# Four-layer graph attention network with residuals and a thresholded third layer

A Trainium2 kernel in raw Bass, and a series of changes to it. Each change is traced through the code, then its result is given.

The kernel first streams the integer adjacency matrix in, turns it into 0/1 values on the vector engine, and packs it into 16-bit words with matmuls. In the same pass it normalises, transposes and projects the input rows for layer 0. It then makes five sweeps over 16 groups of 512 rows: for each group the vector engine unpacks masks and writes 64 `q` tiles through a ring of 8, and the tensor engine multiplies them with `vals` into one of two PSUM accumulators. The vector engine turns a finished accumulator into new rows while the next group is swept, the scalar engine does exponentials, row copies and normalisation, and `sp` moves the rows of `x` in and out. All engines are ordered by named semaphores with running counts.

## The inputs

The reference program's inputs, by name, type and shape:

~~~text
x: float32 [8192, 128]
adj: int32 [8192, 8192]
L0_gnn_W: float32 [128, 128]
L0_gnn_a: float32 [256, 1]
L1_gnn_W: float32 [128, 128]
L1_gnn_a: float32 [256, 1]
L2_gnn_W: float32 [128, 128]
L2_gnn_a: float32 [256, 1]
L3_gnn_W: float32 [128, 128]
L3_gnn_a: float32 [256, 1]
~~~

## The kernel

This version passes the check below.

~~~python
from contextlib import ExitStack
import numpy as np
import concourse.bass as bass
from concourse import mybir
P = 128
F = 128
N = 8192
BLOCKS = 4
W = P * BLOCKS
GROUPS = N // W
KT = N // P
CHUNKS = 4
JC = KT // CHUNKS
WORDS = W // 16
RING = 8
AJ = 4
PIECES = KT // AJ
ADJ_RING = 4
VRING = 2
ONE = 0x4000
MASK_VALUE = 2.0
ALPHA = 0.2
EPS = 1e-5
THR = 1e-4
BIG = 2.0 ** 60
LN_SHIFT = 43
F32 = mybir.dt.float32
BF16 = mybir.dt.bfloat16
U16 = mybir.dt.uint16
I32 = mybir.dt.int32
ALU = mybir.AluOpType
ACT = mybir.ActivationFunctionType
AX = mybir.AxisListType
RMAX = bass.bass_isa.ReduceOp.max
SWEEPS = [(0, "full"), (1, "full"), (2, "count"), (2, "kept"), (3, "full")]
class Group:
    def __init__(self, half, parity):
        self.half, self.parity = half, parity
        self.value = half * 2 + parity
def every_group(eng, body, tail):
    body(Group(0, 0), None, True)
    with eng.Fori(0, GROUPS // 2 - 1) as p:
        body(Group(p, 1), Group(p, 0), True)
        body(Group(p + 1, 0), Group(p, 1), True)
    body(Group(GROUPS // 2 - 1, 1), Group(GROUPS // 2 - 1, 0), False)
    tail(Group(GROUPS // 2 - 1, 1))
class Chain:
    def __init__(self, eng, sem):
        self.eng, self.sem, self.base, self.n = eng, sem, 0, 0
    def at(self, base):
        self.base, self.n = base, 0
    def __call__(self, ins):
        self.n += 1
        ins.then_inc(self.sem, 1)
        self.eng.wait_ge(self.sem, self.base + self.n)
def build(nc, x, adj, ws, avs, out):
    x_rows = x.rearrange("(g q p) f -> g p q f", q=BLOCKS, p=P)
    out_rows = out.rearrange("(g q p) f -> g p q f", q=BLOCKS, p=P)
    xs = nc.dram_tensor("x_between_layers", (N, F), F32).ap()
    xs_rows = xs.rearrange("(g q p) f -> g p q f", q=BLOCKS, p=P)
    adj_pieces = adj.rearrange("(g q p) (k c) -> g k p q c", q=BLOCKS, p=P, c=AJ * P)
    with ExitStack() as ctx:
        def sb(name, shape, dt):
            return ctx.enter_context(nc.sbuf_tensor(name, shape, dt))
        def ps(name, shape):
            return ctx.enter_context(nc.psum_tensor(name, shape, F32))
        def sem(name):
            return ctx.enter_context(nc.semaphore(name))
        bits = sb("bits", [P, GROUPS, KT, WORDS], U16)
        vals = sb("vals", [P, KT, F + 1], F32)
        wh = sb("wh", [P, KT, F], F32)
        mask = sb("mask", [P, 2, JC, W], U16)
        q = sb("q", [P, RING, W], F32)
        rrow = sb("rrow", [P, 2, W], F32)
        taurow = sb("taurow", [P, 2, W], F32)
        keep = sb("keep", [P, VRING, 2, W], BF16)
        diag = sb("diag", [P, BLOCKS, P], F32)
        xin = sb("xin", [P, BLOCKS, F], F32)
        xnew = sb("xnew", [P, BLOCKS, F], F32)
        e = sb("e", [P, BLOCKS, F], F32)
        hT = sb("hT", [P, BLOCKS, F], F32)
        w_sb = sb("w_sb", [P, 4, F], F32)
        a_sb = sb("a_sb", [P, 4, 2], F32)
        wa = sb("wa", [P, 4, 2], F32)
        ident = sb("ident", [P, P], F32)
        ones = sb("ones", [P, P], F32)
        nth = sb("nth", [P, P], F32)
        packer = sb("packer", [P, BLOCKS, WORDS], BF16)
        mean = sb("mean", [P, F], F32)
        s = sb("s", [P, 2, KT], F32)
        smax = sb("smax", [P, 1], F32)
        S = sb("S", [P, 1], F32)
        shift = sb("shift", [P, 2], F32)
        R = sb("R", [P, KT], F32)
        D = sb("D", [P, KT], F32)
        r = sb("r", [P, KT], F32)
        tau = sb("tau", [P, KT], F32)
        t1 = sb("t1", [P, KT], F32)
        t2 = sb("t2", [P, KT], F32)
        sbig = sb("sbig", [P, KT], F32)
        valid = sb("valid", [P, KT], F32)
        validb = sb("validb", [P, KT], BF16)
        den = sb("den", [P, KT], F32)
        cnt = sb("cnt", [P, KT], F32)
        kappa = sb("kappa", [P, KT], F32)
        den4 = sb("den4", [P, BLOCKS], F32)
        none4 = sb("none4", [P, BLOCKS], F32)
        rec4 = sb("rec4", [P, BLOCKS], F32)
        stats = sb("stats", [P, BLOCKS, 6], F32)
        mean2 = sb("mean2", [P, BLOCKS], F32)
        ve = sb("ve", [P, BLOCKS], F32)
        sd = sb("sd", [P, BLOCKS], F32)
        rs = sb("rs", [P, BLOCKS], F32)
        rt = sb("rt", [P, BLOCKS], F32)
        nm = sb("nm", [P, BLOCKS], F32)
        acc = [ps(f"acc{k}", [P, 2, 512]) for k in range(2)]
        ps_bc = ps("ps_bc", [P, 512])
        ps_tr = ps("ps_tr", [P, 512])
        ps_wh = ps("ps_wh", [P, 512])
        ps_s = ps("ps_s", [P, 512])
        o, h, wT = xnew, e, hT
        adj_int = mask[:, :, :, :].rearrange("p a b c -> p (a b c)").bitcast(I32).rearrange(
            "p (n q c) -> p n q c", n=ADJ_RING, q=BLOCKS)
        adj_bf = q[:, :, :].rearrange("p a b -> p (a b)").bitcast(BF16).rearrange(
            "p (n q c) -> p n q c", n=ADJ_RING, q=BLOCKS)
        mask_bf = mask[:, :, :, :].rearrange("p a b c -> p (a b c)").bitcast(BF16).rearrange(
            "p (a b c) -> p a b c", a=2, b=JC)
        pack_bank = [acc[k // 2][:, k % 2, :] for k in range(4)]
        consts_ready = sem("consts_ready")
        weights_in = sem("weights_in")
        wT_done = sem("wT_done")
        wT_copied = sem("wT_copied")
        wa_done = sem("wa_done")
        wa_copied = sem("wa_copied")
        adj_in = [sem(f"adj_in{k}") for k in range(ADJ_RING)]
        adj_binary = sem("adj_binary")
        adj_packed = sem("adj_packed")
        bits_ready = sem("bits_ready")
        mask_ready = sem("mask_ready")
        q_ready = sem("q_ready")
        q_used = sem("q_used")
        acc_free = sem("acc_free")
        diag_ready = sem("diag_ready")
        row_done = sem("row_done")
        row_ready = sem("row_ready")
        keep_ready = sem("keep_ready")
        keep_used = sem("keep_used")
        mask_kept = sem("mask_kept")
        var_ready = [sem(f"var_ready{k}") for k in range(4)]
        sd_ready = [sem(f"sd_ready{k}") for k in range(4)]
        norm_ready = [sem(f"norm_ready{k}") for k in range(4)]
        h_ready = [sem(f"h_ready{k}") for k in range(4)]
        tr_done = [sem(f"tr_done{k}") for k in range(4)]
        hT_ready = [sem(f"hT_ready{k}") for k in range(4)]
        wh_done = [sem(f"wh_done{k}") for k in range(4)]
        wh_ready = [sem(f"wh_ready{k}") for k in range(4)]
        ln_chain = [sem(f"ln_chain{k}") for k in range(4)]
        out_chain = [sem(f"out_chain{k}") for k in range(5)]
        elu_arg = [sem(f"elu_arg{k}") for k in range(4)]
        elu_exp = [sem(f"elu_exp{k}") for k in range(4)]
        x_new = [sem(f"x_new{k}") for k in range(4)]
        x_in = [[sem(f"x_in{k}_{b}") for b in range(2)] for k in range(5)]
        x_out = [[sem(f"x_out{k}_{b}") for b in range(2)] for k in range(4)]
        smax_ready = sem("smax_ready")
        S_ready = sem("S_ready")
        mean_done = sem("mean_done")
        shift_ready = sem("shift_ready")
        exps_ready = sem("exps_ready")
        vals_ready = sem("vals_ready")
        edge_chain = sem("edge_chain")
        log_arg = sem("log_arg")
        log_ready = sem("log_ready")
        rows_of = [1, 1, 1, 2, 1]
        rows_before = [sum(rows_of[:k]) * GROUPS for k in range(5)]
        mean_index = {0: 0, 1: 1, 3: 2}
        CONSTS = 5 + 16
        block = ctx.enter_context(nc.Block())
        @block.sync
        def _(sp):
            for k in range(4):
                sp.dma_start(w_sb[:, k, :], ws[k]).then_inc(weights_in, 16)
                for c in range(2):
                    sp.dma_start(a_sb[:, k, c:c + 1], avs[k][c * F:(c + 1) * F, :]).then_inc(weights_in, 16)
            def load_rows(k, src, g):
                sp.dma_start(xin[:, :, :], src[g.value]).then_inc(x_in[k][g.parity], 16)
            def pieces(g):
                for k in range(PIECES):
                    if k == 3:
                        sp.wait_ge(h_ready[0], g.value)
                        load_rows(4, x_rows, g)
                    slot = k % ADJ_RING
                    sp.wait_ge(adj_binary, g.value * PIECES + (k + 1 - ADJ_RING))
                    sp.dma_start(adj_int[:, slot, :, :], adj_pieces[g.value, k]).then_inc(adj_in[slot], 16)
            def pieces_first():
                g = Group(0, 0)
                load_rows(4, x_rows, g)
                for k in range(PIECES):
                    slot = k % ADJ_RING
                    if k >= ADJ_RING:
                        sp.wait_ge(adj_binary, k + 1 - ADJ_RING)
                    sp.dma_start(adj_int[:, slot, :, :], adj_pieces[0, k]).then_inc(adj_in[slot], 16)
            pieces_first()
            pieces(Group(0, 1))
            with sp.Fori(1, GROUPS // 2) as p:
                pieces(Group(p, 0))
                pieces(Group(p, 1))
            for k in range(4):
                src = x_rows if k == 0 else xs_rows
                dst = out_rows if k == 3 else xs_rows
                if k == 0:
                    sp.wait_ge(h_ready[0], GROUPS)
                load_rows(k, src, Group(0, 0))
                def store(g, load_next):
                    sp.wait_ge(x_new[k], g.value + 1)
                    sp.dma_start(dst[g.value], xnew[:, :, :]).then_inc(x_out[k][g.parity], 16)
                    if load_next:
                        load_rows(k, src, Group(g.half + g.parity, 1 - g.parity))
                with sp.Fori(0, GROUPS // 2 - 1) as p:
                    store(Group(p, 0), True)
                    store(Group(p, 1), True)
                store(Group(GROUPS // 2 - 1, 0), True)
                store(Group(GROUPS // 2 - 1, 1), False)
                for b in range(2):
                    sp.wait_ge(x_out[k][b], 16 * (GROUPS // 2))
        @block.gpsimd
        def _(pool):
            nc.gpsimd.memset(ident[:, :], 0.0).then_inc(consts_ready, 1)
            nc.gpsimd.memset(packer[:, :, :], 0.0).then_inc(consts_ready, 1)
            nc.gpsimd.memset(ones[:, :], 1.0).then_inc(consts_ready, 1)
            nc.gpsimd.memset(nth[:, :], 1.0 / N).then_inc(consts_ready, 1)
            pool.wait_ge(consts_ready, 4)
            nc.gpsimd.affine_select(out=ident[:, :], in_=ident[:, :], compare_op=ALU.not_equal, fill=1.0,
                                    base=0, pattern=[[-1, P]], channel_multiplier=1).then_inc(consts_ready, 1)
            step = 5
            for b in range(BLOCKS):
                for m in range(4):
                    nc.gpsimd.affine_select(out=packer[:, b, :], in_=packer[:, b, :], compare_op=ALU.not_equal,
                                            fill=float(2 ** (4 * b + m)), base=-WORDS * m,
                                            pattern=[[-1, WORDS]], channel_multiplier=1).then_inc(consts_ready, 1)
                    step += 1
                    pool.wait_ge(consts_ready, step)
            for k in range(4):
                pool.wait_ge(smax_ready, k + 1)
                nc.gpsimd.partition_all_reduce(S[:, :], smax[:, :], P, RMAX).then_inc(S_ready, 1)
        @block.vector
        def _(dve):
            edge = Chain(dve, edge_chain)
            LN_STEPS = 9
            def stats_of(k, xt, g):
                ln = Chain(dve, ln_chain[k])
                ln.at(g.value * LN_STEPS)
                for b in range(BLOCKS):
                    last = nc.vector.bn_stats(stats[:, b, :], xt[:, b, :])
                ln(last)
                nc.vector.tensor_tensor(mean2[:, :], stats[:, :, 1], stats[:, :, 4], ALU.add)
                nc.vector.tensor_tensor(ve[:, :], stats[:, :, 2], stats[:, :, 5], ALU.add)
                ln(nc.vector.tensor_tensor(rt[:, :], stats[:, :, 1], stats[:, :, 4], ALU.subtract))
                ln(nc.vector.tensor_tensor(rt[:, :], rt[:, :], rt[:, :], ALU.mult))
                ln(nc.vector.scalar_tensor_tensor(ve[:, :], rt[:, :], F / 4.0, ve[:, :], ALU.mult, ALU.add))
                nc.vector.tensor_scalar(ve[:, :], ve[:, :], 1.0 / F, EPS, ALU.mult, ALU.add)\
                    .then_inc(var_ready[k], 1)
            def scales_of(k, g):
                ln = Chain(dve, ln_chain[k])
                ln.at(g.value * LN_STEPS + 4)
                dve.wait_ge(sd_ready[k], g.value + 1)
                ln(nc.vector.reciprocal(rs[:, :], sd[:, :]))
                ln(nc.vector.tensor_tensor(rt[:, :], rs[:, :], rs[:, :], ALU.mult))
                ln(nc.vector.tensor_tensor(rt[:, :], rt[:, :], ve[:, :], ALU.mult))
                ln(nc.vector.tensor_scalar(rt[:, :], rt[:, :], -0.5, 1.5, ALU.mult, ALU.add))
                ln(nc.vector.tensor_tensor(rs[:, :], rs[:, :], rt[:, :], ALU.mult))
                assert ln.n == LN_STEPS - 4
                nc.vector.scalar_tensor_tensor(nm[:, :], mean2[:, :], -0.5, rs[:, :], ALU.mult, ALU.mult)\
                    .then_inc(norm_ready[k], 1)
            dve.wait_ge(consts_ready, CONSTS)
            def binary(g, first):
                for k in range(PIECES):
                    slot = k % ADJ_RING
                    dve.wait_ge(adj_in[slot], (g.value * (PIECES // ADJ_RING) + (k // ADJ_RING + 1)) * 16)
                    if not first or k >= ADJ_RING:
                        dve.wait_ge(adj_packed, g.value * PIECES + (k + 1 - ADJ_RING))
                    nc.vector.tensor_scalar(adj_bf[:, slot, :, :], adj_int[:, slot, :, :], 0, None, ALU.is_gt)\
                        .then_inc(adj_binary, 1)
                    if k == 4:
                        dve.wait_ge(x_in[4][g.parity], g.half * 16 + 16)
                        stats_of(0, xin[:, :, :], g)
                    if k == 8:
                        scales_of(0, g)
            binary(Group(0, 0), True)
            binary(Group(0, 1), False)
            with dve.Fori(1, GROUPS // 2) as p:
                binary(Group(p, 0), False)
                binary(Group(p, 1), False)
            dve.wait_ge(adj_packed, GROUPS * PIECES)
            def diagonal(sw, g, n):
                if n < rows_of[sw]:
                    col = [r, tau][n]
                    before = rows_of[sw] * g.value + (rows_before[sw] + n)
                    if not isinstance(before, int) or before > 0:
                        dve.wait_ge(row_done, before)
                    for b in range(BLOCKS):
                        last = nc.vector.tensor_scalar(diag[:, b, :], ident[:, :],
                                                       col[:, bass.ds(g.value * BLOCKS + b, 1)], None, ALU.mult)
                    last.then_inc(diag_ready, 1)
            def start_of_layer(k):
                dve.wait_ge(wh_ready[k], GROUPS)
                nc.vector.tensor_reduce(smax[:, :], s[:, 1, :], AX.X, ALU.max).then_inc(smax_ready, 1)
                if k == 2:
                    edge(nc.vector.tensor_reduce(t1[:, :], wh[:, :, :], AX.X, ALU.add))
                    edge(nc.vector.tensor_scalar(valid[:, :], t1[:, :], 0.0, None, ALU.not_equal))
                    edge(nc.vector.tensor_copy(validb[:, :], valid[:, :]))
                    nc.vector.tensor_scalar(sbig[:, :], s[:, 1, :], BIG, None, ALU.mult)
                dve.wait_ge(S_ready, k + 1)
                nc.vector.tensor_scalar(shift[:, 0:1], S[:, :], ALPHA - 1.0, None, ALU.mult)
                nc.vector.tensor_scalar(shift[:, 1:2], S[:, :], -ALPHA, None, ALU.mult)
                nc.vector.tensor_scalar(t2[:, :], s[:, 0, :], S[:, 0:1], 0.0, ALU.add, ALU.max)\
                    .then_inc(shift_ready, 1)
                dve.wait_ge(exps_ready, k + 1)
                if k == 2:
                    edge(nc.vector.tensor_tensor(D[:, :], D[:, :], valid[:, :], ALU.mult))
                diagonal([0, 1, 2, 4][k], Group(0, 0), 0)
                nc.vector.tensor_copy(vals[:, :, F], D[:, :])
                for c in range(CHUNKS):
                    t = slice(c * JC, (c + 1) * JC)
                    nc.vector.tensor_tensor(vals[:, t, 0:F], wh[:, t, :],
                                            D[:, t].rearrange("p (t o) -> p t o", o=1).broadcast_to([P, JC, F]),
                                            ALU.mult).then_inc(vals_ready, 1)
                if k != 2:
                    dve.wait_ge(mean_done, mean_index[k] + 1)
                    edge(nc.vector.tensor_copy(mean[:, :], ps_s[:, 128:128 + F]))
            def thresholds():
                edge(nc.vector.tensor_scalar(t1[:, :], den[:, :], THR / MASK_VALUE * 2.0 ** LN_SHIFT,
                                             2.0 ** -60, ALU.mult, ALU.max))
                nc.vector.tensor_scalar(t2[:, :], s[:, 0, :], S[:, 0:1], None, ALU.add).then_inc(log_arg, 1)
                dve.wait_ge(log_ready, 1)
                edge(nc.vector.scalar_tensor_tensor(t2[:, :], t2[:, :], ALPHA, t2[:, :], ALU.mult, ALU.max))
                edge(nc.vector.scalar_tensor_tensor(t1[:, :], t1[:, :], -LN_SHIFT * float(np.log(2.0)), t2[:, :],
                                                    ALU.add, ALU.add))
                edge(nc.vector.scalar_tensor_tensor(t1[:, :], t1[:, :], 1.0 / ALPHA, t1[:, :], ALU.mult, ALU.min))
                edge(nc.vector.tensor_tensor(tau[:, :], t1[:, :], s[:, 0, :], ALU.subtract))
                edge(nc.vector.tensor_scalar(t1[:, :], den[:, :], 0.0, None, ALU.is_equal))
                edge(nc.vector.tensor_tensor(t1[:, :], t1[:, :], den[:, :], ALU.add))
                edge(nc.vector.reciprocal(t1[:, :], t1[:, :]))
                edge(nc.vector.scalar_tensor_tensor(kappa[:, :], cnt[:, :], 1.0 / MASK_VALUE, t1[:, :],
                                                    ALU.mult, ALU.mult))
            def column(t, i):
                return t[:, i:i + 1]
            def chunk(sw, g, c):
                kind = SWEEPS[sw][1]
                done = (g.value + sw * GROUPS) * KT + c * JC
                buf = c % 2
                if kind == "count":
                    if not isinstance(done, int) or done >= 2 * JC:
                        dve.wait_ge(q_used, done - JC)
                for b in range(16):
                    op, amount = (ALU.logical_shift_left, 14 - b) if b <= 14 else (ALU.logical_shift_right, 1)
                    last = nc.vector.tensor_scalar(
                        mask[:, buf, :, b * WORDS:(b + 1) * WORDS],
                        bits[:, g.value, c * JC:(c + 1) * JC, :], amount, ONE, op, ALU.bitwise_and)
                last.then_inc(mask_ready, 1)
                dve.wait_ge(mask_ready, (g.value + sw * GROUPS) * CHUNKS + (c + 1))
                for j in range(JC):
                    if kind == "kept" and j % 2 == 0:
                        t = g.value * (KT // 2) + (c * JC + j) // 2
                        dve.wait_ge(keep_ready, t + 1)
                        pair = mask_bf[:, buf, j:j + 2, :]
                        nc.vector.tensor_tensor(pair, pair, keep[:, ((c * JC + j) // 2) % VRING, :, :], ALU.min)\
                            .then_inc(mask_kept, 1)
                        dve.wait_ge(mask_kept, t + 1)
                    tile = done + j
                    if not isinstance(tile, int) or tile >= RING:
                        dve.wait_ge(q_used, tile + (1 - RING))
                    nc.vector.scalar_tensor_tensor(
                        q[:, j % RING, :], rrow[:, g.parity, :], column(R, c * JC + j), mask_bf[:, buf, j, :],
                        ALU.max, ALU.mult).then_inc(q_ready, 1)
            OUT_STEPS = {"full": 5, "count": 1, "kept": 2}
            def outputs(sw, g):
                k, kind = SWEEPS[sw]
                a = acc[g.parity]
                chain = Chain(dve, out_chain[sw])
                chain.at(g.value * OUT_STEPS[kind])
                dve.wait_ge(q_used, (g.value + (sw * GROUPS + 1)) * KT)
                cols = bass.ds(g.value * BLOCKS, BLOCKS)
                if kind == "count":
                    chain(nc.vector.tensor_copy(den[:, cols], a[:, 0, 0:BLOCKS]))
                    nc.vector.tensor_copy(cnt[:, cols], a[:, 0, BLOCKS:2 * BLOCKS]).then_inc(acc_free, 1)
                    dve.wait_ge(acc_free, g.value + (sw * GROUPS + 1))
                    return
                wait_xnew_free(k, g)
                dve.wait_ge(x_in[k][g.parity], g.half * 16 + 16)
                num = a[:, :, 0:2 * (F + 1)].rearrange("p a (b f) -> p a b f", b=2)[:, :, :, 0:F]
                o4 = o[:, :, :].rearrange("p (a b) f -> p a b f", a=2)
                if kind == "full":
                    dens = a[:, :, F:2 * (F + 1):F + 1]
                    d22 = den4[:, :].rearrange("p (a b) -> p a b", a=2)
                    chain(nc.vector.tensor_copy(d22, dens))
                    chain(nc.vector.tensor_scalar(none4[:, :], den4[:, :], 0.0, None, ALU.is_equal))
                    chain(nc.vector.tensor_tensor(den4[:, :], den4[:, :], none4[:, :], ALU.add))
                    chain(nc.vector.reciprocal(rec4[:, :], den4[:, :]))
                    scale = rec4[:, :]
                else:
                    chain(nc.vector.tensor_copy(rec4[:, :], kappa[:, cols]))
                    scale = rec4[:, :]
                scale = scale.rearrange("p (a b o) -> p a b o", a=2, o=1).broadcast_to([P, 2, 2, F])
                ins = nc.vector.tensor_tensor(o4, num, scale, ALU.mult)
                ins.then_inc(acc_free, 1)
                dve.wait_ge(acc_free, g.value + (sw * GROUPS + 1))
                if kind == "full":
                    for b in range(BLOCKS):
                        last = nc.vector.scalar_tensor_tensor(o[:, b, :], mean[:, :], none4[:, b:b + 1], o[:, b, :],
                                                              ALU.mult, ALU.add)
                    chain(last)
                else:
                    chain(nc.vector.tensor_tensor(o[:, :, :], o[:, :, :], wh[:, cols, :], ALU.add))
                if k == 0:
                    nc.vector.tensor_tensor(xnew[:, :, :], xin[:, :, :], o[:, :, :], ALU.add)\
                        .then_inc(x_new[k], 1)
                else:
                    nc.vector.tensor_scalar(e[:, :, :], o[:, :, :], 0.0, None, ALU.min).then_inc(elu_arg[k], 1)
            def wait_xnew_free(k, g):
                if isinstance(g.value, int) and g.value == 0:
                    return
                dve.wait_ge(x_out[k][1 - g.parity], (g.half + g.parity) * 16)
            def new_rows(sw, g):
                k, kind = SWEEPS[sw]
                if kind == "count":
                    return
                xn = xnew[:, :, :]
                if k > 0:
                    nc.vector.scalar_tensor_tensor(o[:, :, :], o[:, :, :], 0.0, xin[:, :, :],
                                                   ALU.max, ALU.add).then_inc(elu_arg[k], 1)
                    dve.wait_ge(elu_arg[k], g.value * 2 + 2)
                    dve.wait_ge(elu_exp[k], g.value + 1)
                    nc.vector.scalar_tensor_tensor(xn, e[:, :, :], -1.0, o[:, :, :], ALU.add, ALU.add)\
                        .then_inc(x_new[k], 1)
                dve.wait_ge(x_new[k], g.value + 1)
                if k < 3:
                    stats_of(k + 1, xn, g)
            def rows_scaled(sw, g):
                k, kind = SWEEPS[sw]
                if kind != "count" and k < 3:
                    scales_of(k + 1, g)
            def body(sw):
                def group(g, before, more):
                    n = rows_of[sw] * g.value + (rows_before[sw] + rows_of[sw])
                    dve.wait_ge(row_ready, n)
                    for c in range(CHUNKS):
                        chunk(sw, g, c)
                        if c == 0:
                            if before:
                                outputs(sw, before)
                            if more:
                                diagonal(sw, Group(g.half + g.parity, 1 - g.parity), 0)
                        if before and c == 1:
                            new_rows(sw, before)
                        if before and c == 2:
                            rows_scaled(sw, before)
                        if more and c == 2:
                            diagonal(sw, Group(g.half + g.parity, 1 - g.parity), 1)
                return group
            def last_tail(sw):
                def tail(g):
                    outputs(sw, g)
                    new_rows(sw, g)
                    rows_scaled(sw, g)
                return tail
            for sw, (k, kind) in enumerate(SWEEPS):
                if kind == "kept":
                    thresholds()
                    diagonal(sw, Group(0, 0), 0)
                    diagonal(sw, Group(0, 0), 1)
                else:
                    start_of_layer(k)
                every_group(dve, body(sw), last_tail(sw))
        @block.tensor
        def _(pe):
            def transposes(k, g):
                pe.wait_ge(h_ready[k], g.value + 1)
                for b in range(BLOCKS):
                    last = nc.tensor.transpose(ps_tr[:, b * P:(b + 1) * P], h[:, b, :], ident[:, :])
                last.then_inc(tr_done[k], 1)
            def project(k, g):
                pe.wait_ge(hT_ready[k], g.value + 1)
                for b in range(BLOCKS):
                    nc.tensor.matmul(ps_wh[:, b * F:(b + 1) * F], hT[:, b, :], w_sb[:, k, :], start=True, stop=True)
                for b in range(BLOCKS):
                    last = nc.tensor.matmul(ps_s[:, 2 * b:2 * b + 2], hT[:, b, :], wa[:, k, :],
                                            start=True, stop=True)
                last.then_inc(wh_done[k], 1)
            pe.wait_ge(weights_in, 16 * 12)
            pe.wait_ge(consts_ready, CONSTS)
            for k in range(4):
                last = nc.tensor.transpose(ps_tr[:, k * P:(k + 1) * P], w_sb[:, k, :], ident[:, :])
            last.then_inc(wT_done, 1)
            pe.wait_ge(wT_copied, 1)
            for k in range(4):
                last = nc.tensor.matmul(ps_s[:, 2 * k:2 * k + 2], wT[:, k, :], a_sb[:, k, :], start=True, stop=True)
            last.then_inc(wa_done, 1)
            pe.wait_ge(wa_copied, 1)
            def pack(g, first):
                for k in range(PIECES):
                    quarter, slot = k // 4, k % ADJ_RING
                    if not first and k % 4 == 0:
                        pe.wait_ge(bits_ready, g.value * 4 + (quarter - 3))
                    pe.wait_ge(adj_binary, g.value * PIECES + (k + 1))
                    for t in range(AJ):
                        at = ((k % 4) * AJ + t) * WORDS
                        for b in range(BLOCKS):
                            last = nc.tensor.matmul(pack_bank[quarter][:, at:at + WORDS],
                                                    adj_bf[:, slot, b, t * P:(t + 1) * P], packer[:, b, :],
                                                    start=(b == 0), stop=(b == BLOCKS - 1))
                    last.then_inc(adj_packed, 1)
                    if k == 12:
                        transposes(0, g)
                    if k == 14:
                        project(0, g)
            pack(Group(0, 0), True)
            pack(Group(0, 1), False)
            with pe.Fori(1, GROUPS // 2) as p:
                pack(Group(p, 0), False)
                pack(Group(p, 1), False)
            def spread(sw, g, n):
                if n < rows_of[sw]:
                    done = rows_of[sw] * g.value + (rows_before[sw] + n)
                    pe.wait_ge(diag_ready, done + 1)
                    if not isinstance(done, int) or done > 0:
                        pe.wait_ge(row_ready, done)
                    for b in range(BLOCKS):
                        last = nc.tensor.matmul(ps_bc[:, b * P:(b + 1) * P], ones[:, :], diag[:, b, :],
                                                start=True, stop=True)
                    last.then_inc(row_done, 1)
            def mean_row(k):
                pe.wait_ge(wh_ready[k], GROUPS)
                for t in range(KT):
                    last = nc.tensor.matmul(ps_s[:, 128:128 + F], nth[:, :], wh[:, t, :],
                                            start=(t == 0), stop=(t == KT - 1))
                last.then_inc(mean_done, 1)
            def sweep_chunk(sw, g, c, middle):
                kind = SWEEPS[sw][1]
                a = acc[g.parity]
                for j in range(JC):
                    t = c * JC + j
                    pe.wait_ge(q_ready, (g.value + sw * GROUPS) * KT + (t + 1))
                    for b in range(BLOCKS):
                        weights = q[:, j % RING, b * P:(b + 1) * P]
                        if kind == "count":
                            nc.tensor.matmul(a[:, 0, b:b + 1], weights, vals[:, t, F:F + 1],
                                             start=(t == 0 and b == 0), stop=(t == KT - 1),
                                             skip_group_check=True)
                            last = nc.tensor.matmul(a[:, 0, BLOCKS + b:BLOCKS + b + 1],
                                                    mask_bf[:, c % 2, j, b * P:(b + 1) * P], validb[:, t:t + 1],
                                                    start=False, stop=(t == KT - 1), skip_group_check=True)
                        else:
                            at = (b % 2) * (F + 1)
                            last = nc.tensor.matmul(a[:, b // 2, at:at + F + 1], weights, vals[:, t, :],
                                                    start=(t == 0 and b % 2 == 0), stop=(t == KT - 1),
                                                    skip_group_check=True)
                    last.then_inc(q_used, 1)
                    if j == JC // 2 - 1:
                        middle()
            def body(sw):
                k, kind = SWEEPS[sw]
                projects = kind != "count" and k < 3
                def group(g, before, more):
                    n = g.value + (sw * GROUPS - 1)
                    if not isinstance(n, int) or n > 0:
                        pe.wait_ge(acc_free, n)
                    for c in range(CHUNKS):
                        def middle():
                            if c == 3 and more:
                                spread(sw, Group(g.half + g.parity, 1 - g.parity), 1)
                            if c == 3 and before and projects:
                                transposes(k + 1, before)
                        sweep_chunk(sw, g, c, middle)
                        if c == 1 and more:
                            spread(sw, Group(g.half + g.parity, 1 - g.parity), 0)
                        if c == 3 and before and projects:
                            project(k + 1, before)
                return group
            def last_tail(sw):
                k, kind = SWEEPS[sw]
                def tail(g):
                    if kind != "count" and k < 3:
                        transposes(k + 1, g)
                        project(k + 1, g)
                return tail
            for sw, (k, kind) in enumerate(SWEEPS):
                spread(sw, Group(0, 0), 0)
                spread(sw, Group(0, 0), 1)
                if kind != "kept":
                    if k != 2:
                        mean_row(k)
                    pe.wait_ge(vals_ready, CHUNKS * (k + 1))
                every_group(pe, body(sw), last_tail(sw))
        @block.scalar
        def _(act):
            act.wait_ge(wT_done, 1)
            nc.scalar.activation(wT[:, :, :], ps_tr[:, :].rearrange("p (k f) -> p k f", k=4), ACT.Copy)\
                .then_inc(wT_copied, 1)
            act.wait_ge(wa_done, 1)
            nc.scalar.activation(wa[:, :, :], ps_s[:, 0:8].rearrange("p (k c) -> p k c", k=4), ACT.Copy)\
                .then_inc(wa_copied, 1)
            def deviations(k, g):
                act.wait_ge(var_ready[k], g.value + 1)
                nc.scalar.activation(sd[:, :], ve[:, :], ACT.Sqrt).then_inc(sd_ready[k], 1)
            def normalised(k, xt, g):
                act.wait_ge(norm_ready[k], g.value + 1)
                if not isinstance(g.value, int) or g.value > 0:
                    act.wait_ge(tr_done[k], g.value)
                for b in range(BLOCKS):
                    last = nc.scalar.activation(h[:, b, :], xt[:, b, :], ACT.Relu, bias=nm[:, b:b + 1],
                                                scale=rs[:, b:b + 1])
                last.then_inc(h_ready[k], 1)
            def copy_hT(k, g):
                act.wait_ge(tr_done[k], g.value + 1)
                nc.scalar.activation(hT[:, :, :], ps_tr[:, :].rearrange("p (b f) -> p b f", b=BLOCKS), ACT.Copy)\
                    .then_inc(hT_ready[k], 1)
            def copy_wh(k, g):
                act.wait_ge(wh_done[k], g.value + 1)
                cols = bass.ds(g.value * BLOCKS, BLOCKS)
                nc.scalar.activation(wh[:, cols, :], ps_wh[:, :].rearrange("p (b f) -> p b f", b=BLOCKS), ACT.Copy)
                nc.scalar.activation(s[:, :, cols], ps_s[:, 0:2 * BLOCKS].rearrange("p (b c) -> p c b", c=2),
                                     ACT.Copy).then_inc(wh_ready[k], 1)
            def words(g):
                for quarter in range(4):
                    act.wait_ge(adj_packed, g.value * PIECES + 4 * (quarter + 1))
                    nc.scalar.activation(
                        bits[:, g.value, quarter * JC:(quarter + 1) * JC, :],
                        pack_bank[quarter].rearrange("p (t n) -> p t n", t=JC), ACT.Copy).then_inc(bits_ready, 1)
                    if quarter == 1:
                        deviations(0, g)
                        normalised(0, xin[:, :, :], g)
                    if quarter == 2:
                        copy_hT(0, g)
                copy_wh(0, g)
            with act.Fori(0, GROUPS // 2) as p:
                words(Group(p, 0))
                words(Group(p, 1))
            def copy_rows(sw, g, n):
                if n < rows_of[sw]:
                    row = [rrow, taurow][n]
                    act.wait_ge(row_done, rows_of[sw] * g.value + (rows_before[sw] + n + 1))
                    nc.scalar.activation(row[:, g.parity, :], ps_bc[:, :], ACT.Copy).then_inc(row_ready, 1)
            def elu_exp_of(k, g):
                act.wait_ge(elu_arg[k], g.value * 2 + 1)
                nc.scalar.activation(e[:, :, :], e[:, :, :], ACT.Exp).then_inc(elu_exp[k], 1)
            def keep_tile(g, t):
                n = g.value * (KT // 2) + t
                if not isinstance(n, int) or n >= VRING:
                    act.wait_ge(mask_kept, n + (1 - VRING))
                for j in range(2):
                    last = nc.scalar.activation(keep[:, t % VRING, j, :], taurow[:, g.parity, :], ACT.Relu,
                                                scale=-BIG, bias=sbig[:, 2 * t + j:2 * t + j + 1])
                last.then_inc(keep_ready, 1)
            def steps(sw, g, before, more):
                k, kind = SWEEPS[sw]
                todo = []
                if before and kind != "count" and k > 0:
                    todo.append((JC + 4, lambda: elu_exp_of(k, before)))
                if more:
                    todo.append((2 * JC + 4, lambda: copy_rows(sw, Group(g.half + g.parity, 1 - g.parity), 0)))
                if before and kind != "count" and k < 3:
                    xt = xnew[:, :, :]
                    todo.append((2 * JC + 8, lambda: deviations(k + 1, before)))
                    todo.append((3 * JC + 4, lambda: normalised(k + 1, xt, before)))
                if more:
                    todo.append((3 * JC + 12, lambda: copy_rows(sw, Group(g.half + g.parity, 1 - g.parity), 1)))
                if before and kind != "count" and k < 3:
                    todo.append((KT, lambda: copy_hT(k + 1, before)))
                    todo.append((KT, lambda: copy_wh(k + 1, before)))
                return todo
            def body(sw):
                kind = SWEEPS[sw][1]
                def group(g, before, more):
                    todo = steps(sw, g, before, more)
                    if kind == "kept":
                        act.wait_ge(row_ready, rows_of[sw] * g.value + (rows_before[sw] + 2))
                        for t in range(KT // 2):
                            while todo and todo[0][0] <= 2 * t:
                                todo.pop(0)[1]()
                            keep_tile(g, t)
                    for _, do in todo:
                        do()
                return group
            def last_tail(sw):
                k, kind = SWEEPS[sw]
                def tail(g):
                    if kind == "count":
                        return
                    if k > 0:
                        elu_exp_of(k, g)
                    if k < 3:
                        deviations(k + 1, g)
                        normalised(k + 1, xnew[:, :, :], g)
                        copy_hT(k + 1, g)
                        copy_wh(k + 1, g)
                return tail
            for sw, (k, kind) in enumerate(SWEEPS):
                if kind == "kept":
                    act.wait_ge(log_arg, 1)
                    nc.scalar.activation(t1[:, :], t1[:, :], ACT.Ln).then_inc(log_ready, 1)
                else:
                    act.wait_ge(shift_ready, k + 1)
                    nc.scalar.activation(R[:, :], s[:, 1, :], ACT.Exp, scale=1.0 - ALPHA, bias=shift[:, 0:1])
                    nc.scalar.activation(D[:, :], s[:, 1, :], ACT.Exp, scale=ALPHA, bias=shift[:, 1:2])
                    nc.scalar.activation(r[:, :], t2[:, :], ACT.Exp, scale=ALPHA - 1.0).then_inc(exps_ready, 1)
                copy_rows(sw, Group(0, 0), 0)
                copy_rows(sw, Group(0, 0), 1)
                every_group(act, body(sw), last_tail(sw))
_WS = [f"L{k}_gnn_W" for k in range(4)]
_AS = [f"L{k}_gnn_a" for k in range(4)]
def kernel(**inputs):
    import numpy as _np
    import concourse.bacc as _bacc
    from concourse import mybir as _mybir
    from concourse.bass_utils import run_bass_kernel_spmd as _run
    nc = _bacc.Bacc("TRN2", target_bir_lowering=False, num_devices=1)
    arrays, aps = {}, {}
    for name in ["x", "adj"] + _WS + _AS:
        a = _np.ascontiguousarray(inputs[name])
        arrays[f"in_{name}_dram"] = a
        aps[name] = nc.dram_tensor(f"in_{name}_dram", a.shape, _mybir.dt.from_np(a.dtype), kind="ExternalInput").ap()
    out = nc.dram_tensor("out_0_dram", (N, F), F32, kind="ExternalOutput").ap()
    build(nc, aps["x"], aps["adj"], [aps[n] for n in _WS], [aps[n] for n in _AS], out)
    r = _run(nc, [arrays], core_ids=[0])
    return r.results[0]["out_0_dram"]
~~~

## The check

Each version is built for the chip and then run in the instruction-level simulator with its race detector on. The run must end, and the outputs must be finite and agree with the reference within bounds. A version can fail by a data race (a PSUM bank conflict among them), a semaphore race, a deadlock, NaN or inf, wrong values, a read of memory that it has not written, or a refusal by the build. The simulator fills memory that was never written with NaN and refuses most reads of bytes that still belong to an earlier tile.

## Change 1, to the kernel above

~~~diff
--- before.py
+++ after.py
@@ -214,6 +214,7 @@
                     sp.wait_ge(x_new[k], g.value + 1)
                     sp.dma_start(dst[g.value], xnew[:, :, :]).then_inc(x_out[k][g.parity], 16)
                     if load_next:
+                        sp.wait_ge(x_out[k][g.parity], g.half * 16 + 16)
                         load_rows(k, src, Group(g.half + g.parity, 1 - g.parity))
                 with sp.Fori(0, GROUPS // 2 - 1) as p:
                     store(Group(p, 0), True)
@@ -310,7 +311,9 @@
                     edge(nc.vector.tensor_copy(validb[:, :], valid[:, :]))
                     nc.vector.tensor_scalar(sbig[:, :], s[:, 1, :], BIG, None, ALU.mult)
                 dve.wait_ge(S_ready, k + 1)
-                nc.vector.tensor_scalar(shift[:, 0:1], S[:, :], ALPHA - 1.0, None, ALU.mult)
+                first = nc.vector.tensor_scalar(shift[:, 0:1], S[:, :], ALPHA - 1.0, None, ALU.mult)
+                if k == 0:
+                    first.then_inc(acc_free, 1)
                 nc.vector.tensor_scalar(shift[:, 1:2], S[:, :], -ALPHA, None, ALU.mult)
                 nc.vector.tensor_scalar(t2[:, :], s[:, 0, :], S[:, 0:1], 0.0, ALU.add, ALU.max)\
                     .then_inc(shift_ready, 1)
@@ -383,9 +386,8 @@
                 if kind == "count":
                     chain(nc.vector.tensor_copy(den[:, cols], a[:, 0, 0:BLOCKS]))
                     nc.vector.tensor_copy(cnt[:, cols], a[:, 0, BLOCKS:2 * BLOCKS]).then_inc(acc_free, 1)
-                    dve.wait_ge(acc_free, g.value + (sw * GROUPS + 1))
+                    dve.wait_ge(acc_free, g.value + (sw * GROUPS + 2))
                     return
-                wait_xnew_free(k, g)
                 dve.wait_ge(x_in[k][g.parity], g.half * 16 + 16)
                 num = a[:, :, 0:2 * (F + 1)].rearrange("p a (b f) -> p a b f", b=2)[:, :, :, 0:F]
                 o4 = o[:, :, :].rearrange("p (a b) f -> p a b f", a=2)
@@ -403,7 +405,7 @@
                 scale = scale.rearrange("p (a b o) -> p a b o", a=2, o=1).broadcast_to([P, 2, 2, F])
                 ins = nc.vector.tensor_tensor(o4, num, scale, ALU.mult)
                 ins.then_inc(acc_free, 1)
-                dve.wait_ge(acc_free, g.value + (sw * GROUPS + 1))
+                dve.wait_ge(acc_free, g.value + (sw * GROUPS + 2))
                 if kind == "full":
                     for b in range(BLOCKS):
                         last = nc.vector.scalar_tensor_tensor(o[:, b, :], mean[:, :], none4[:, b:b + 1], o[:, b, :],
@@ -561,9 +563,8 @@
                 k, kind = SWEEPS[sw]
                 projects = kind != "count" and k < 3
                 def group(g, before, more):
-                    n = g.value + (sw * GROUPS - 1)
-                    if not isinstance(n, int) or n > 0:
-                        pe.wait_ge(acc_free, n)
+                    if not isinstance(g.value, int) or g.value + sw > 0:
+                        pe.wait_ge(acc_free, g.value + sw * GROUPS)
                     for c in range(CHUNKS):
                         def middle():
                             if c == 3 and more:
@@ -604,8 +605,6 @@
                 nc.scalar.activation(sd[:, :], ve[:, :], ACT.Sqrt).then_inc(sd_ready[k], 1)
             def normalised(k, xt, g):
                 act.wait_ge(norm_ready[k], g.value + 1)
-                if not isinstance(g.value, int) or g.value > 0:
-                    act.wait_ge(tr_done[k], g.value)
                 for b in range(BLOCKS):
                     last = nc.scalar.activation(h[:, b, :], xt[:, b, :], ACT.Relu, bias=nm[:, b:b + 1],
                                                 scale=rs[:, b:b + 1])
~~~

The change makes `sp` wait for each store before the next load, drops `wait_xnew_free` and the `tr_done` wait in `normalised`, and adds an early `acc_free` increment with its waits renumbered. Two things are to be checked: whether every write of `xnew` in `outputs` follows the end of the store that reads it, and whether every write of `h` in `normalised` follows the `transposes` that read its previous contents.

In `outputs` the first write of `xnew`, under the name `o`, is the `tensor_tensor` into `o4`. Before it stands `dve.wait_ge(x_in[k][g.parity], g.half * 16 + 16)`, which needs the load of group g. `sp` issues that load behind the added `x_out` wait for group g-1. One store of a parity adds 16, so store number half+1 brings the count to exactly `g.half * 16 + 16`. Group 0 of a later layer is loaded behind the closing waits for 16 * 8 = 128 on both parities. Each write therefore follows the end of the store that read `xnew`.

`transposes` of group g-1 raises `tr_done[k]` to g. The scalar engine waits for that same value in `copy_hT` of group g-1, which stands before `normalised` of group g both in `words` and in the sweeps' `todo` lists, so the old `h` has been read.

`first` sets `acc_free` to 1 before any output, and the waits in `outputs` and on the tensor engine each rise by one, so each still stands for the same finished group.

Verdict: it passes the check.

Result: the version passed the check.

## Change 2, to the kernel above

~~~diff
--- before.py
+++ after.py
@@ -291,9 +291,8 @@
                 binary(Group(p, 0), False)
                 binary(Group(p, 1), False)
             dve.wait_ge(adj_packed, GROUPS * PIECES)
-            def diagonal(sw, g, n):
-                if n < rows_of[sw]:
-                    col = [r, tau][n]
+            def diagonal(sw, g):
+                for n, col in enumerate([r, tau][:rows_of[sw]]):
                     before = rows_of[sw] * g.value + (rows_before[sw] + n)
                     if not isinstance(before, int) or before > 0:
                         dve.wait_ge(row_done, before)
@@ -317,7 +316,7 @@
                 dve.wait_ge(exps_ready, k + 1)
                 if k == 2:
                     edge(nc.vector.tensor_tensor(D[:, :], D[:, :], valid[:, :], ALU.mult))
-                diagonal([0, 1, 2, 4][k], Group(0, 0), 0)
+                diagonal([0, 1, 2, None, 4][k + (k == 3)], Group(0, 0))
                 nc.vector.tensor_copy(vals[:, :, F], D[:, :])
                 for c in range(CHUNKS):
                     t = slice(c * JC, (c + 1) * JC)
@@ -449,13 +448,11 @@
                             if before:
                                 outputs(sw, before)
                             if more:
-                                diagonal(sw, Group(g.half + g.parity, 1 - g.parity), 0)
+                                diagonal(sw, Group(g.half + g.parity, 1 - g.parity))
                         if before and c == 1:
                             new_rows(sw, before)
                         if before and c == 2:
                             rows_scaled(sw, before)
-                        if more and c == 2:
-                            diagonal(sw, Group(g.half + g.parity, 1 - g.parity), 1)
                 return group
             def last_tail(sw):
                 def tail(g):
@@ -466,8 +463,7 @@
             for sw, (k, kind) in enumerate(SWEEPS):
                 if kind == "kept":
                     thresholds()
-                    diagonal(sw, Group(0, 0), 0)
-                    diagonal(sw, Group(0, 0), 1)
+                    diagonal(sw, Group(0, 0))
                 else:
                     start_of_layer(k)
                 every_group(dve, body(sw), last_tail(sw))
@@ -518,8 +514,8 @@
             with pe.Fori(1, GROUPS // 2) as p:
                 pack(Group(p, 0), False)
                 pack(Group(p, 1), False)
-            def spread(sw, g, n):
-                if n < rows_of[sw]:
+            def spread(sw, g):
+                for n in range(rows_of[sw]):
                     done = rows_of[sw] * g.value + (rows_before[sw] + n)
                     pe.wait_ge(diag_ready, done + 1)
                     if not isinstance(done, int) or done > 0:
@@ -566,13 +562,11 @@
                         pe.wait_ge(acc_free, n)
                     for c in range(CHUNKS):
                         def middle():
-                            if c == 3 and more:
-                                spread(sw, Group(g.half + g.parity, 1 - g.parity), 1)
                             if c == 3 and before and projects:
                                 transposes(k + 1, before)
                         sweep_chunk(sw, g, c, middle)
                         if c == 1 and more:
-                            spread(sw, Group(g.half + g.parity, 1 - g.parity), 0)
+                            spread(sw, Group(g.half + g.parity, 1 - g.parity))
                         if c == 3 and before and projects:
                             project(k + 1, before)
                 return group
@@ -584,12 +578,13 @@
                         project(k + 1, g)
                 return tail
             for sw, (k, kind) in enumerate(SWEEPS):
-                spread(sw, Group(0, 0), 0)
-                spread(sw, Group(0, 0), 1)
                 if kind != "kept":
+                    spread(sw, Group(0, 0))
                     if k != 2:
                         mean_row(k)
                     pe.wait_ge(vals_ready, CHUNKS * (k + 1))
+                else:
+                    spread(sw, Group(0, 0))
                 every_group(pe, body(sw), last_tail(sw))
         @block.scalar
         def _(act):
@@ -635,9 +630,8 @@
             with act.Fori(0, GROUPS // 2) as p:
                 words(Group(p, 0))
                 words(Group(p, 1))
-            def copy_rows(sw, g, n):
-                if n < rows_of[sw]:
-                    row = [rrow, taurow][n]
+            def copy_rows(sw, g):
+                for n, row in enumerate([rrow, taurow][:rows_of[sw]]):
                     act.wait_ge(row_done, rows_of[sw] * g.value + (rows_before[sw] + n + 1))
                     nc.scalar.activation(row[:, g.parity, :], ps_bc[:, :], ACT.Copy).then_inc(row_ready, 1)
             def elu_exp_of(k, g):
@@ -657,14 +651,11 @@
                 if before and kind != "count" and k > 0:
                     todo.append((JC + 4, lambda: elu_exp_of(k, before)))
                 if more:
-                    todo.append((2 * JC + 4, lambda: copy_rows(sw, Group(g.half + g.parity, 1 - g.parity), 0)))
+                    todo.append((2 * JC + 4, lambda: copy_rows(sw, Group(g.half + g.parity, 1 - g.parity))))
                 if before and kind != "count" and k < 3:
                     xt = xnew[:, :, :]
                     todo.append((2 * JC + 8, lambda: deviations(k + 1, before)))
                     todo.append((3 * JC + 4, lambda: normalised(k + 1, xt, before)))
-                if more:
-                    todo.append((3 * JC + 12, lambda: copy_rows(sw, Group(g.half + g.parity, 1 - g.parity), 1)))
-                if before and kind != "count" and k < 3:
                     todo.append((KT, lambda: copy_hT(k + 1, before)))
                     todo.append((KT, lambda: copy_wh(k + 1, before)))
                 return todo
@@ -673,7 +664,6 @@
                 def group(g, before, more):
                     todo = steps(sw, g, before, more)
                     if kind == "kept":
-                        act.wait_ge(row_ready, rows_of[sw] * g.value + (rows_before[sw] + 2))
                         for t in range(KT // 2):
                             while todo and todo[0][0] <= 2 * t:
                                 todo.pop(0)[1]()
@@ -703,8 +693,7 @@
                     nc.scalar.activation(R[:, :], s[:, 1, :], ACT.Exp, scale=1.0 - ALPHA, bias=shift[:, 0:1])
                     nc.scalar.activation(D[:, :], s[:, 1, :], ACT.Exp, scale=ALPHA, bias=shift[:, 1:2])
                     nc.scalar.activation(r[:, :], t2[:, :], ACT.Exp, scale=ALPHA - 1.0).then_inc(exps_ready, 1)
-                copy_rows(sw, Group(0, 0), 0)
-                copy_rows(sw, Group(0, 0), 1)
+                copy_rows(sw, Group(0, 0))
                 every_group(act, body(sw), last_tail(sw))
 _WS = [f"L{k}_gnn_W" for k in range(4)]
 _AS = [f"L{k}_gnn_a" for k in range(4)]
~~~

The change merges the separate row calls of `diagonal`, `spread` and `copy_rows` into one loop per call and removes the scalar engine's `row_ready` wait in the kept sweep. Two things are to be checked: whether each `row_done` wait inside `diagonal` can be met without `q` tiles that the vector engine issues after it, and whether `keep_tile` reads `taurow` only after the copy that fills it has completed.

The kept sweep is `sw` 3, with 48 rows before it and two rows per group. After chunk 0 of group 0 the vector engine calls `diagonal` for group 1, whose second pass waits for `row_done` 48 + 2 + 1 = 51. That increment comes from `spread` for group 1, which the tensor engine issues after `sweep_chunk` with `c == 1`. That chunk needs `q` tiles 16 to 31, which the vector engine issues only after `diagonal`. The wait cannot be met, so a deadlock lies there. It lies behind chunk 0, however, and chunk 0 itself waits for `keep_ready` from `keep_tile`.

For group 0, `copy_rows` ends with the `ACT.Copy` into `taurow[:, 0, :]`, issued behind `row_done` 50 and incrementing `row_ready`. The next scalar instruction is the `ACT.Relu` of `keep_tile`, which reads `taurow[:, 0, :]`; with `n` = 0 it has no `mask_kept` wait, and no `row_ready` wait remains.

The Trainium skill's VectorE page says that the DRAIN after an op does not make a read after a write on one engine safe, and includes a ScalarE case; here neither a wait nor an explicit drain stands between the two instructions. The read of `taurow` races with its write, before the circle is reached.

Verdict: it fails with a data race.

Result: the version failed with a data race.

~~~text
RaceCondition: Single-core race (core 0)
READ(taurow) without proper synchronization with prior op WRITE(taurow) which is Activation instruction #526, but this READ is only synchronized with Activation instructions through #525.
Prior Instruction I-19848 : ACT Activation wait:S[row_done]>=50 out=[dt.float32@taurow_set:[[1024, 128], [1, 512]]] in=[dt.float32@ps_bc_set:[[512, 128], [1, 512]], 0, 1, 0] func=ActivationFunctionType.Copy  update:S[row_ready]++1
Current Instruction I-19849 : ACT Activation out=[dt.bfloat16@keep_set:[[2048, 128], [1, 512]]] in=[dt.float32@taurow_set:[[1024, 128], [1, 512]], dt.float32@sbig_set:[[64, 128], [1, 1]], -1152921504606847000, 0] func=ActivationFunctionType.Relu 
~~~

## Change 3, on top of change 1

~~~diff
--- before.py
+++ after.py
@@ -418,10 +418,6 @@
                         .then_inc(x_new[k], 1)
                 else:
                     nc.vector.tensor_scalar(e[:, :, :], o[:, :, :], 0.0, None, ALU.min).then_inc(elu_arg[k], 1)
-            def wait_xnew_free(k, g):
-                if isinstance(g.value, int) and g.value == 0:
-                    return
-                dve.wait_ge(x_out[k][1 - g.parity], (g.half + g.parity) * 16)
             def new_rows(sw, g):
                 k, kind = SWEEPS[sw]
                 if kind == "count":
@@ -605,6 +601,8 @@
                 nc.scalar.activation(sd[:, :], ve[:, :], ACT.Sqrt).then_inc(sd_ready[k], 1)
             def normalised(k, xt, g):
                 act.wait_ge(norm_ready[k], g.value + 1)
+                if not isinstance(g.value, int) or g.value > 0:
+                    act.wait_ge(tr_done[k], g.value)
                 for b in range(BLOCKS):
                     last = nc.scalar.activation(h[:, b, :], xt[:, b, :], ACT.Relu, bias=nm[:, b:b + 1],
                                                 scale=rs[:, b:b + 1])
~~~

The change deletes the definition of `wait_xnew_free` and puts back the `tr_done` wait in `normalised`. Two things are to be checked: whether no remaining code calls `wait_xnew_free`, and whether the `tr_done` count awaited in `normalised` is reached by `transposes` that the tensor engine can issue before that group's `h` is ready.

In the version it starts from, `outputs` goes from the count branch straight to `dve.wait_ge(x_in[k][g.parity], g.half * 16 + 16)`. The name `wait_xnew_free` then occurs once, at its own `def`; `new_rows`, `rows_scaled` and `last_tail` do not call it. Deleting the definition leaves no unresolved call and removes no instruction. The order of `xnew` against the store stays with the `x_out` wait in `store`, which precedes the load that `x_in` counts.

For group g `normalised` now awaits `tr_done[k]` >= g, and `transposes` adds one per group, so groups 0 to g-1 must have been transposed. `transposes` of group g-1 waits for `h_ready[k]` >= g, which the scalar engine gives in `normalised` of group g-1; it does not need `h` of group g. The scalar engine has moreover already waited for the same value g in `copy_hT` of group g-1, earlier in its own stream, in `words` and in the `todo` lists alike. The count is present when the restored wait is reached, and at group 0 the wait asks for 0, so it holds up nothing.

Verdict: it passes the check.

Result: the version passed the check.

## Change 4, to the kernel above

~~~diff
--- before.py
+++ after.py
@@ -403,7 +403,7 @@
                 scale = scale.rearrange("p (a b o) -> p a b o", a=2, o=1).broadcast_to([P, 2, 2, F])
                 ins = nc.vector.tensor_tensor(o4, num, scale, ALU.mult)
                 ins.then_inc(acc_free, 1)
-                dve.wait_ge(acc_free, g.value + (sw * GROUPS + 1))
+                dve.wait_ge(acc_free, g.value + (sw * GROUPS + 2))
                 if kind == "full":
                     for b in range(BLOCKS):
                         last = nc.vector.scalar_tensor_tensor(o[:, b, :], mean[:, :], none4[:, b:b + 1], o[:, b, :],
~~~

The change raises by one the `acc_free` count that `outputs` awaits after the `tensor_tensor` that writes `o4`; increments and other waits stay as printed. Two things are to be checked: whether the increments of `acc_free` issued up to that wait can reach its count in every group, and whether the wait in the count branch agrees with the same running total.

In this kernel `acc_free` is incremented only in `outputs`, once per group. In sweep 0 the vector engine calls `outputs` for group 0 after chunk 0 of group 1. Its `tensor_tensor` into `o4` brings `acc_free` from 0 to 1, and the raised wait then asks for 0 + 0 + 2 = 2. The second increment stands in `outputs` of group 1, later on the same engine, so the vector engine parks on its own future work.

The others stop behind it. Group 0 gave 64 `q` tiles and chunk 0 of group 1 gave 16, so the tensor engine waits for `q_ready` 81 with 80 issued. The scalar engine's `copy_rows` for group 2 waits for `row_done` 3, whose `diagonal` comes after `outputs`. `sp` waits for `x_new[0]` 1, which comes after the parked wait. None of them can raise `acc_free`, so the circle is closed.

The count branch, in sweep 2, still asks for `g.value + (sw * GROUPS + 1)`, which is 33 for group 0: 32 earlier outputs plus its own. That agrees with the running total, but it is never reached.

Verdict: it deadlocks.

Result: the version deadlocked.

~~~text
DeadlockException: Deadlock detected!
simulate(): machine quiescent with 29 timeline(s) still parked — deadlock:
  core 0 I-10561: parked on DeviceAcquire { device: Engine { engine: PE, component: WAIT_STAGE }, role: OTHER, parts: DeviceParts { mask: 65535, mode: 0 } }
  core 0 I-10561: parked on SemWait { wait: SyncWait { sync_type: semaphore, id: 114, ant_name: Some("q_ready"), wait_mode: sem_ge_reg, wait_value: None, wait_reg: Some("PE_tmp_10558") }, receive_overhead_ns: 29 }
  core 0 I-10562: parked on DeviceAcquire { device: Engine { engine: PE, component: WAIT_STAGE }, role: OTHER, parts: DeviceParts { mask: 65535, mode: 0 } }
  core 0 I-10563: parked on DeviceAcquire { device: Engine { engine: PE, component: WAIT_STAGE }, role: OTHER, parts: DeviceParts { mask: 65535, mode: 0 } }
[cut]
~~~
